# A change to a kernel

A Trainium2 kernel in raw Bass. Each change is traced through the code before it is run; then its result is given, and at the end why.

## The inputs

From the reference program:

~~~python
kernel_name = 'mk_decoder_postln_d2_seqx_r4_a55b09'
~~~

The reference program's inputs, by name, type and shape:

~~~text
x: float32 [4, 1024, 256]
ctx_1024: float32 [4, 77, 256]
L0_attn_rel_pos: float32 [1]
L0_attn_Wq: float32 [256, 256]
L0_attn_Wk: float32 [256, 256]
L0_attn_Wv: float32 [256, 256]
L0_attn_Wo: float32 [256, 256]
L0_xattn_W_out: float32 [256, 256]
L0_xattn_b_out: float32 [256]
L0_ffn_router_w: float32 [256, 64]
L0_ffn_router_b: float32 [64]
L0_ffn_w1: float32 [64, 256, 64]
L0_ffn_b1: float32 [64, 64]
L0_ffn_w2: float32 [64, 64, 256]
L0_ffn_b2: float32 [64, 256]
L0_ffn_sw1: float32 [2, 256, 512]
L0_ffn_sb1: float32 [2, 512]
L0_ffn_sw2: float32 [2, 512, 256]
L0_ffn_sb2: float32 [2, 256]
L1_attn_w_q: float32 [64, 256]
L1_attn_w_k: float32 [64, 256]
L1_attn_w_v: float32 [64, 256]
L1_attn_w_o: float32 [256, 64]
L1_attn_gate: float32 [1]
L1_attn_memory: float32 [64, 64]
L1_attn_memory_norm: float32 [64]
L1_xattn_W_q: float32 [256, 256]
L1_xattn_W_k: float32 [256, 256]
L1_xattn_W_v: float32 [256, 256]
L1_xattn_W_o: float32 [256, 256]
L1_xattn_b_o: float32 [256]
L1_ffn_router_w: float32 [8, 256]
L1_ffn_w_gate: float32 [8, 512, 256]
L1_ffn_w_up: float32 [8, 512, 256]
L1_ffn_w_down: float32 [8, 256, 512]
~~~

## The kernel

This version passes the check below. Parts that the changes do not touch are left out, as marked.

~~~python
from contextlib import ExitStack
import numpy as np
import concourse.bass as bass
from concourse import mybir
F32 = mybir.dt.float32
ALU = mybir.AluOpType
ACT = mybir.ActivationFunctionType
AX = mybir.AxisListType
P = 128
NB, SEQ, DM = 4, 1024, 256
NT = NB * SEQ
KC = DM // P
# ... lines 13 to 16 left out
RH, RD = 8, 32
MEM = 64
STEPS = SEQ // P
LN_EPS = 1e-5
CLIP = 1e-6
E0, H0, HS, ES = 64, 64, 512, 2
E1, H1, K1 = 8, 512, 2
CAP = NT + P
K0 = 8
R0 = 2 * P
PAIRS0 = (NT * K0 // R0 + E0) // 2
ROWS0 = 2 * PAIRS0 * R0
ROWS1 = NT * K1 // P + E1
ROW = DM + 4
# ... lines 31 to 40 left out
def take(nc, sems, name):
    sems.append(nc.alloc_semaphore(name))
    return sems[-1]
# ... lines 44 to 47 left out
        self.eng, self.sem, self.n = eng, sem, 0
# ... lines 49 to 55 left out
    order = []
    for n in range(STEPS + max(ahead for _, ahead, _ in sequence)):
        for stage, ahead, part in sequence:
# ... lines 59 to 86 left out
def attention_phase(nc, sems, layer, d, src, src_t, dst, dst_t, experts, prefetch, lists, listed=None, spare=None,
                    slots=None, weights=None, page_ends=None):
    first = layer == 0
    order = steady(SEQUENCE0 if first else SEQUENCE1)
    prep_jobs = [] if first else [(("key", b, 0), "narrow") for b in range(NB)]
    plan = Banks(prep_jobs + bank_jobs(order), {"wide": ["w"], "narrow": [0, 1, 2, 3]})
    score_scale = 1.0 if first else float(XD) ** -0.5
    E = experts
    TS = NB * P
    with ExitStack() as ctx:
        def sb(name, shape, dt=F32):
            return ctx.enter_context(nc.sbuf_tensor(f"{name}_{layer}", shape, dt))
        def sem(name):
            return take(nc, sems, f"{name}_{layer}")
        wide = ctx.enter_context(nc.psum_tensor(f"wide_{layer}", [P, 4, 512], F32))
        psum = {k: ctx.enter_context(nc.psum_tensor(f"bank{k}_{layer}", [P, 512], F32)) for k in range(4)}
        psum["w"] = wide
        ident = sb("ident", [P, P])
# ... lines 105 to 115 left out
        half = sb("half", [P, NB])
        eps = sb("eps", [P, NB])
# ... lines 118 to 123 left out
        stats = sb("stats", [P, 2, NB, 6])
        mv = sb("mv", [P, 2, NB, 2])
# ... lines 126 to 139 left out
            xt = sb("xt", [P, 2, KC, TS])
# ... lines 141 to 156 left out
            before = sb("before", [P, P])
# ... lines 158 to 162 left out
            base = sb("base", [P, E])
# ... lines 164 to 179 left out
            xt = sb("xt", [P, KC, TS])
# ... lines 181 to 191 left out
            before = sb("before", [P, P])
            ones_sq = sb("ones_sq", [P, P])
            list_at = sb("list_at", [P, E])
            dest = sb("dest", [P, NB, K1])
# ... lines 196 to 207 left out
            unit = sb("unit", [P, 1])
# ... lines 209 to 220 left out
        consts = sem("consts")
        ready = sem("ready")
# ... lines 223 to 226 left out
        xt_in = [sem(f"xt_in{k}") for k in range(2)] if first else None
        mv_done = [sem("mv1_done"), sem("mv2_done")]
        rstd = [sem("rstd1"), sem("rstd2")]
# ... lines 230 to 238 left out
        scattered = [sem(f"scattered{k}") for k in range(3 if first else 1)]
# ... lines 240 to 259 left out
        def blanks(i):
            most = [(NB * P * K0 * (n + 1) // R0 + E - 1) // 8 + 1 for n in range(STEPS)]
            return range(most[i - 1] if i else 0, most[i])
# ... lines 263 to 266 left out
        loads = [(ident[:], d["ident"]), (head_mask[:], d["head_mask"]), (causal[:], d["causal"]),
                 (wout[:], col(d["wout"])), (bout[:], d["bout"]), (router[:], col(d["router"])),
                 (ctx_t, d["ctx_t"].rearrange("b (c p) n -> p b c n", p=P))]
# ... lines 270 to 288 left out
        block = ctx.enter_context(nc.Block())
        @block.sync
        def _(sp):
            def load(i):
                span = slice(i * P, (i + 1) * P)
                sp.dma_start(x[:, i % 2], src[:, span, :].rearrange("b s n -> s b n")).then_inc(x_in[i % 2], 16)
# ... lines 295 to 310 left out
            for n in range(STEPS + 3):
# ... lines 312 to 321 left out
                if 0 <= i < STEPS:
# ... lines 323 to 333 left out
                    else:
                        sp.wait_ge(x2_done, NB * (i + 1))
                        sp.dma_start(out_rows[span], rows[:, :, 0, 0:DM]).then_inc(sent_rows, 16)
# ... lines 337 to 344 left out
            sp.wait_ge(sent_rows, 16 * STEPS)
            if first:
                sp.wait_ge(sent_cols, 64 * STEPS)
        @block.gpsimd
        def _(pool):
            step = Step(pool, pool_step)
            def norm_scale(which, i):
                var, mean = mv[:, which, :, 1], mv[:, which, :, 0]
                pool.wait_ge(mv_done[which], 2 * (i + 1))
# ... lines 354 to 356 left out
                nc.gpsimd.tensor_tensor(rs[:, which, 3], rs[:, which, 2], rs[:, which, 1], ALU.mult)\
                    .then_inc(rstd[which], 1)
            nc.gpsimd.memset(half[:], -0.5)
            nc.gpsimd.memset(minus[:], -1.0)
            nc.gpsimd.memset(eps[:], LN_EPS).then_inc(pool_ready, 1)
# ... lines 362 to 364 left out
            if not first:
                nc.gpsimd.memset(unit[:], 1.0).then_inc(pool_ready, 1)
                nc.gpsimd.memset(rows[:], 0.0).then_inc(pool_ready, 1)
            pool.wait_ge(pool_ready, POOL_READY - (2 if first else 0))
            pool.wait_ge(consts, 16 * len(loads))
# ... lines 370 to 373 left out
            for stage, i, part_no in order:
                if stage == "ln1":
                    norm_scale(0, i)
                    pool.wait_ge(x1_done, NB * (i + 1))
                    if i >= ahead:
                        emptied(pool, ("wout", i - ahead, 1))
                    nc.gpsimd.tensor_tensor(x1b[:, i % ahead], x[:, i % 2], bout[:].unsqueeze(1).broadcast_to([P, NB, DM]), ALU.add)\
                        .then_inc(x1b_done, 1)
                if stage == "ln2":
                    norm_scale(1, i)
                    if not first:
                        pool.wait_ge(x2_done, NB * (i + 1))
# ... lines 386 to 392 stand in the diff
                        for k in range(0, 5) if part_no == 0 else range(5, K0):
                            pool.indirect_dma_start(
                                out=lists, out_offset=bass.IndirectOffsetOnAxis(ap=slots[:, b, i, k:k + 1], axis=0),
                                in_=z2[i % 3][:, b, :], in_offset=None).then_inc(scattered[i % 3], 16)
                if stage == "rank" and not first:
                    pool.wait_ge(slot_done, i + 1)
                    pool.wait_ge(copy_done, i + 1)
                    for b in range(NB):
                        for k in range(K1):
                            at = b * K1 + k
                            pool.indirect_dma_start(
                                out=lists, out_offset=bass.IndirectOffsetOnAxis(ap=slot_u[:, at:at + 1], axis=0),
                                in_=rows[:, b, k, :], in_offset=None).then_inc(scattered[0], 16)
            if not first:
# ... lines 407 to 413 stand in the diff
                empties(nc.scalar.activation(out, in_, ACT.Copy), job)
            if not first:
                act.wait_ge(consts, 16 * len(loads))
                nc.scalar.activation(small[:, 0:1], gate[:], ACT.Exp, scale=-1.0).then_inc(gate_exp, 1)
            for job in order:
                stage, i, p = job
                pair = slice(2 * p, 2 * p + 2)
                if stage in ("v", "kt"):
                    ps = filled(act, job)
                    move((v if stage == "v" else kr)[:, pair], ps[:].rearrange("p (b n) -> p b n", b=2), job)
                if stage == "mix":
                    ps = filled(act, job)
                    move(ot[:, :, p * 2 * P:(p + 1) * 2 * P], ps[:].rearrange("p (c n) -> p c n", c=KC), job)
# ... lines 427 to 758 left out
        def _(pe):
# ... lines 760 to 785 left out
            for job in order:
# ... lines 787 to 969 left out
                if stage == "pv":
                    emptied(pe, ("sc", i, p))
                    for what in range(2):
                        for c in range(KC):
                            at = (what * KC + c) * P
# ... lines 975 to 1006 left out
                if stage == "cwt":
                    pe.wait_ge(cw_done, i + 1)
                    for b in range(NB):
                        ins = tr(out[0:E, toks(b)], cw[:, b], ident[:])
                    fills(ins, job)
                if stage == "b2":
                    emptied(pe, ("cwt", i, 0))
                    for bb in range(2):
                        ins = mm(out[:, bb * DM:(bb + 1) * DM], cwt[:, toks(2 * p + bb)], b2[:], start=True, stop=True)
                    fills(ins, job)
# ... lines 1017 to 1025 stand in the diff
        def sem(name):
# ... lines 1027 to 1041 stand in the diff
        plan_i = sb("plan_i", [1, P, 2], I32)
        x = sb("x", [P, NX, 2, 2, DM])
        xt = sb("xt", [P, 2, 2, KC, R0])
        w1s = sb("w1s", [P, NW, 2, KC, H0])
# ... lines 1046 to 1053 stand in the diff
        x_full = [sem(f"x_full{h}") for h in range(2)]
        xt_done = [sem(f"xt_done{h}") for h in range(2)]
        staged = sem("staged")
        h_full, h_done = sem("h_full"), sem("h_done")
# ... lines 1058 to 1117 stand in the diff
            def work(ins):
# ... lines 1119 to 1125 stand in the diff
                for h in range(2):
                    lanes = slice(h * H0, (h + 1) * H0)
                    e = dve.value_load(plan_i[0:1, j, h:h + 1], min_val=0, max_val=E0 - 1)
                    nc.vector.tensor_copy(w1s[:, j % NW, h], w1[:, :, bass.ds(e * H0, H0)]).then_inc(staged, 1)
# ... lines 1130 to 1186 stand in the diff
                pe.wait_ge(h_done, j + 1)
                for t in range(2):
                    for h in range(2):
                        lanes = slice(h * H0, (h + 1) * H0)
                        if j and t == 0:
                            pe.wait_ge(y_done[h], j)
                        ins = mm(yp[h][:, t * DM:(t + 1) * DM], ht[lanes, j % 2, t * P:(t + 1) * P],
# ... lines 1194 to 1358 stand in the diff
    LOOP = (ROWS1 - 2) // 2
    with ExitStack() as ctx:
        def sb(name, shape, dt=F32):
            return ctx.enter_context(nc.sbuf_tensor(f"d_{name}", shape, dt))
        def sem(name):
            return take(nc, sems, f"d_{name}")
        def bank(name):
            return ctx.enter_context(nc.psum_tensor(f"d_{name}", [P, 512], F32))
        gp, up = [bank(f"gp{k}") for k in range(2)], [bank(f"up{k}") for k in range(2)]
        xp, hp, yp, tp = bank("xp"), bank("hp"), bank("yp"), bank("tp")
        wd = sb("wd", [P, E1 * HC, DM])
        ident = sb("ident", [P, P])
        ones_sq = sb("ones_sq", [P, P])
        list_at = sb("list_at", [P, E1])
        tile_no = sb("tile_no", [P, ROWS1])
# ... lines 1374 to 1380 left out
        passed = sb("passed", [P, 2, ROWS1, E1])
# ... lines 1382 to 1385 left out
        xt = sb("xt", [P, 2, KC, P])
        gate = sb("gate", [P, 2, H1])
        h = sb("h", [P, 2, H1])
        ht = sb("ht", [P, 2, HC, P])
        y = sb("y", [P, 2, DM])
        dest = sb("dest", [P, 2], U32)
        weight = sb("weight", [P, 2])
        gspot = sb("gspot", [P, 2, 2])
        ready = sem("ready")
        seen = sem("seen")
        consts = sem("consts")
        total = sem("total")
        plan = sem("plan")
        filled = sem("filled")
        x_in = [sem(f"x_in{k}") for k in range(2)]
        x_full, xt_done = sem("x_full"), sem("xt_done")
        taken = sem("taken")
        g_full, u_full = sem("g_full"), sem("u_full")
        g_done, h_done = sem("g_done"), sem("h_done")
        h_full, ht_done = sem("h_full"), sem("ht_done")
        y_full, y_done = sem("y_full"), sem("y_done")
        sent = [sem(f"sent{k}") for k in range(2)]
        loads = [(wd[:], d["wd"].rearrange("(c p) n -> p c n", p=P)), (ident[:], d["ident"]),
                 (ones_sq[:], d["ones_sq"]), (list_at[:], d["list_at"]), (tile_no[:], d["tile_no"]),
                 (padding[:], d["padding"])]
        PLANNED = 12
        block = ctx.enter_context(nc.Block())
# ... lines 1413 to 1425 left out
            def load(k, span):
                at = sp.value_load(row_i[0:1, span], min_val=0, max_val=E1 * CAP + E1 * P - P)
                sp.dma_start(x[:, k], lists[bass.ds(at, P), :]).then_inc(x_in[k], 16)
# ... lines 1429 to 1448 left out
        def scalar_tile(act, T, k, first=False, last=False):
# ... lines 1450 to 1460 left out
        def _(act):
            act.wait_ge(x_full, 1)
            nc.scalar.activation(xt[:, 0], xp[:, 0:DM].rearrange("p (c n) -> p c n", c=KC), ACT.Copy)\
                .then_inc(xt_done, 1)
            scalar_tile(act, 0, 0, first=True)
            with act.Fori(0, LOOP) as i:
                for k in (1, 0):
                    scalar_tile(act, 2 * i + 2 - k, k)
            scalar_tile(act, ROWS1 - 1, 1, last=True)
# ... lines 1470 to 1487 left out
            def work(ins):
                step[0] += 1
                ins.then_inc(plan, 1)
                dve.wait_ge(plan, step[0])
# ... lines 1492 to 1530 left out
            def rows_in(k, n):
                pe.wait_ge(x_in[k], 16 * n + 16)
                for c in range(KC):
                    ins = tr(xp[:, c * P:(c + 1) * P], x[:, k, c * P:(c + 1) * P], ident[:])
                ins.then_inc(x_full, 1)
            def inward(T, k, at, first=False):
                e = pe.value_load(expert_i[0:1, at], min_val=0, max_val=E1 - 1)
                pe.wait_ge(xt_done, T + 1)
                if not first:
                    pe.wait_ge(h_done, T - 1)
                for out, w, full in ((gp, wg, g_full), (up, wu, u_full)):
                    for c in range(KC):
                        ins = mm(out[k][:], xt[:, k, c], w[:, c, bass.ds(e * H1, H1)], start=c == 0, stop=c == KC - 1)
                    ins.then_inc(full, 1)
# ... lines 1545 to 1551 left out
            def outward(T, k, at):
                e = pe.value_load(expert_i[0:1, at], min_val=0, max_val=E1 - 1)
                pe.wait_ge(ht_done, T + 1)
                pe.wait_ge(y_done, T)
                for c in range(HC):
                    ins = mm(yp[:, 0:DM], ht[:, k, c], wd_flat[:, bass.ds(e * (HC * DM) + c * DM, DM)],
                             start=c == 0, stop=c == HC - 1)
                ins.then_inc(y_full, 1)
# ... lines 1560 to 1575 left out
def final_phase(nc, sems, src, results, out_rows):
    with ExitStack() as ctx:
        def sb(name, shape):
            return ctx.enter_context(nc.sbuf_tensor(f"f_{name}", shape, F32))
        def sem(name):
            return take(nc, sems, f"f_{name}")
        R = 4
        x = sb("x", [P, R, SUB, DM])
        y = sb("y", [P, R, K1, SUB, DM])
        stats = sb("stats", [P, SUB, 6])
        mv = sb("mv", [P, SUB, 4])
        half = sb("half", [P, 1])
        eps = sb("eps", [P, 1])
        loaded = [sem(f"loaded{k}") for k in range(R)]
        ready = sem("ready")
        chain = sem("chain")
        mv_done, ve_done, rstd = sem("mv_done"), sem("ve_done"), sem("rstd")
        out_done, sent = sem("out_done"), [sem(f"sent{k}") for k in range(R)]
        block = ctx.enter_context(nc.Block())
# ... lines 1595 to 1597 left out
        def _(sp):
            for T in range(TILES):
                k = T % R
                if T >= R:
                    sp.wait_ge(sent[k], 16 * (T // R))
                sp.dma_start(x[:, k], tiled(src[T * TOK:(T + 1) * TOK, :])).then_inc(loaded[k], 16)
                for c in range(K1):
                    at = c * NT + T * TOK
                    sp.dma_start(y[:, k, c], tiled(results[at:at + TOK, :])).then_inc(loaded[k], 16)
        @block.scalar
        def _(act):
            for T in range(TILES):
                act.wait_ge(out_done, T + 1)
                act.dma_start(tiled(out_rows[T * TOK:(T + 1) * TOK, :]), x[:, T % R]).then_inc(sent[T % R], 16)
            for k in range(R):
                act.wait_ge(sent[k], 16 * (TILES // R))
        @block.gpsimd
        def _(pool):
            nc.gpsimd.memset(half[:], -0.5)
            nc.gpsimd.memset(eps[:], LN_EPS).then_inc(ready, 1)
            pool.wait_ge(ready, 1)
            for T in range(TILES):
                pool.wait_ge(mv_done, T + 1)
                nc.gpsimd.tensor_tensor(mv[:, :, 2], mv[:, :, 1], eps[:].broadcast_to([P, SUB]), ALU.add)\
                    .then_inc(ve_done, 1)
                pool.wait_ge(ve_done, T + 1)
                nc.gpsimd.tensor_tensor(mv[:, :, 3], mv[:, :, 2], half[:].broadcast_to([P, SUB]), ALU.pow)\
                    .then_inc(rstd, 1)
        @block.vector
        def _(dve):
            n = 0
            for T in range(TILES):
# ... lines 1630 to 1642 left out
                ins.then_inc(mv_done, 1)
                dve.wait_ge(rstd, T + 1)
# ... lines 1645 to 1647 left out
                ins.then_inc(out_done, 1)
def decoder(nc, a, out):
    def scratch(name, shape):
        return nc.dram_tensor(name, shape, F32, kind="Internal").ap()
    res1, res1_t = scratch("res1", [NT, DM]), scratch("res1_t", [DM, NT])
    lists0, results0 = scratch("lists0", [ROWS0, DM]), scratch("results0", [ROWS0, DM])
    mid = scratch("mid", [NT, DM])
    res2 = scratch("res2", [NT, DM])
    lists = scratch("lists", [E1 * CAP + E1 * P, ROW])
    results = scratch("results", [K1 * NT + 2 * E1 * P, DM])
# ... lines 1658 to 1667 left out
    with ExitStack() as ctx:
        big = ctx.enter_context(nc.sbuf_tensor("big", [P, 4 * 4096], F32))
        sems = []
        def end_phase():
            nc.clear_and_free_semaphores(sems)
            nc.all_engine_barrier()
            sems.clear()
        w_in = ctx.enter_context(nc.semaphore("w_in"))
        listed = ctx.enter_context(nc.sbuf_tensor("listed", [P, E1], F32))
        page_ends0 = ctx.enter_context(nc.sbuf_tensor("page_ends0", [P, STEPS, E0], F32))
        slots0 = ctx.enter_context(nc.sbuf_tensor("slots0", [P, NB, STEPS, K0], mybir.dt.uint32))
        weights0 = ctx.enter_context(nc.sbuf_tensor("weights0", [P, NB, STEPS, K0], F32))
        halves = [big[:, n * 8192:(n + 1) * 8192] for n in range(2)]
        as_cols = [t.rearrange("p (c n) -> p c n", c=KC) for t in halves]
        def load_layer0(sp):
            sp.dma_start(as_cols[0], a["L0_w1"].rearrange("(c p) n -> p c n", p=P)).then_inc(w_in, 16)
        def load_layer1(sp):
            for t, name in zip(as_cols, ("L1_wg", "L1_wu")):
                sp.dma_start(t, a[name].rearrange("(c p) n -> p c n", p=P)).then_inc(w_in, 16)
# ... lines 1687 to 1697 stand in the diff
        end_phase()
        gated_phase(nc, sems, dict(wd=a["L1_wd"], **{k: a[k] for k in ("ident", "ones_sq", "list_at", "tile_no",
                                                                       "padding")}),
                    as_cols[0], as_cols[1], w_in, lists, listed[:], results)
        end_phase()
        final_phase(nc, sems, res2, results, out)
def shape_constants():
    gamma = 1.0 - 2.0 ** (-5.0 - np.arange(RH))
    at = np.arange(P)
    diff = at[None, :] - at[:, None]
# ... lines 1708 to 1722 left out
        "tile_no": np.broadcast_to(np.arange(ROWS1), (P, ROWS1)),
# ... lines 1724 to 1762 left out
~~~

## The check

Each version is built for the chip and then run in the instruction-level simulator with its race detector on. The run must end, and the outputs must be finite and agree with the reference within bounds. A version can fail by a data race, a semaphore race, a deadlock, NaN or inf, wrong values, a read of memory that it has not written, or a refusal by the build. The simulator fills memory that was never written with NaN and refuses most reads of bytes that still belong to an earlier tile.

## Change 1, to the kernel above

~~~diff
--- before.py
+++ after.py
@@ -386,7 +386,7 @@
                         nc.gpsimd.tensor_tensor(rows[:, :, 1, 0:DM], rows[:, :, 0, 0:DM],
                                                 unit[:].unsqueeze(1).broadcast_to([P, NB, DM]), ALU.mult)\
                             .then_inc(copy_done, 1)
-                if stage == "put":
+                if stage == "put" and i < STEPS - 1:
                     pool.wait_ge(slot_done, i + 1)
                     pool.wait_ge(blank[i], 16 * len(blanks(i)))
                     for b in range(NB):
@@ -407,7 +407,8 @@
                 pool.wait_ge(scattered[0], 16 * NB * K1 * STEPS)
             else:
                 for k in range(3):
-                    pool.wait_ge(scattered[k], 16 * NB * K0 * len(range(k, STEPS, 3)))
+                    pool.wait_ge(scattered[k], 16 * NB * K0 * len(range(k, STEPS - 1, 3)))
+                pool.wait_ge(blank[STEPS - 1], 16 * len(blanks(STEPS - 1)))
         @block.scalar
         def _(act):
             def move(out, in_, job):
@@ -1017,9 +1018,46 @@
 TOK = 512
 SUB = TOK // P
 TILES = NT // TOK
-def expert_phase(nc, sems, d, w1, w_in, lists, page_ends, results):
+UNITS = ES * HS // P
+TOTAL = STEPS * UNITS
+PAGES_OF_STEP = [(NB * P * K0 * (s + 1)) // R0 + E0 - 1 for s in range(STEPS)]
+def feed_order():
+    begun = (PAGES_OF_STEP[0] + 1) // 2
+    order, unit, eighth = [], [0], [0]
+    def units(n):
+        for _ in range(n):
+            if unit[0] <= TOTAL:
+                order.append(("unit", unit[0]))
+                if unit[0] and unit[0] % UNITS == 0:
+                    order.append(("base", unit[0] // UNITS - 1))
+                unit[0] += 1
+    def sums(n):
+        for _ in range(n):
+            if eighth[0] < STEPS * K0 and ("base", eighth[0] // K0) in order:
+                order.append(("sum", eighth[0]))
+                if eighth[0] >= K0 and eighth[0] % K0 == 4:
+                    order.append(("norm", eighth[0] // K0 - 1))
+                eighth[0] += 1
+    units(13)
+    for j in range(PAIRS0):
+        order.append(("pair", j))
+        if j < begun:
+            units(1 if j % 6 == 5 else 0)
+        else:
+            units((j - begun + 1) * 3 // 4 - (j - begun) * 3 // 4)
+        if j >= begun + 2:
+            sums(1)
+    while unit[0] <= TOTAL:
+        units(1)
+        sums(1)
+    sums(STEPS * K0)
+    order.append(("norm", STEPS - 1))
+    return order
+def feed_phase(nc, sems, d, w1, w_in, lists, page_ends, results, slots, weights, last_x2, last_slots, src, src_t, dst,
+               spare):
     I32 = mybir.dt.int32
-    PAIRS, NX, NW, NY = PAIRS0, 3, 3, 3
+    PAIRS, NX, NW, NY, NG, NA = PAIRS0, 3, 3, 2, 4, 3
+    order = feed_order()
     with ExitStack() as ctx:
         def sb(name, shape, dt=F32):
             return ctx.enter_context(nc.sbuf_tensor(f"e_{name}", shape, dt))
@@ -1027,15 +1065,18 @@
             return take(nc, sems, f"e_{name}")
         def bank(name):
             return ctx.enter_context(nc.psum_tensor(f"e_{name}", [P, 512], F32))
-        xp = [[bank(f"xp{h}{k}") for k in range(2)] for h in range(2)]
-        hp = [bank(f"hp{k}") for k in range(2)]
+        xp = [bank(f"xp{h}") for h in range(2)]
+        hp = bank("hp")
         yp = [bank(f"yp{h}") for h in range(2)]
+        sp_h = bank("sp_h")
+        sp_y = [bank(f"sp_y{k}") for k in range(2)]
+        picked = spare[:, 0:NG * NB * DM].rearrange("p (g b n) -> p g b n", g=NG, b=NB)
+        acc = [spare[:, n:n + NB * DM].rearrange("p (b n) -> p b n", b=NB) for n in (4096, 5120, 7168)]
         ident = sb("ident", [P, P])
         tile_no = sb("tile_no", [P, NB * K1])
         w2 = sb("w2", [P, E0, DM + 1])
         b1 = sb("b1", [P, 2, E0 // 2])
         number = sb("number", [P, 2])
-        passed = sb("passed", [P, 2, STEPS * E0])
         sums = sb("sums", [P, 2])
         of_page_i = sb("of_page_i", [P, 2, 2], I32)
         of_page = sb("of_page", [P, 2])
@@ -1046,8 +1087,19 @@
         w2s = sb("w2s", [P, NW, DM + 1])
         ht = sb("ht", [P, 2, R0])
         y = sb("y", [P, NY, 2, 2, DM])
-        consts = sem("consts")
+        passed = y[:].rearrange("p a b c n -> p (a b c n)")[:, 0:2 * STEPS * E0].rearrange("p (h n) -> p h n", h=2)
+        sw1 = sb("sw1", [P, KC, ES * HS])
+        sw2 = sb("sw2", [P, UNITS, DM])
+        sb1 = sb("sb1", [P, UNITS])
+        sx = sb("sx", [P, 2, KC, NB * P])
+        sh = sb("sh", [P, 2, NB * P])
+        half = sb("half", [P, NB])
+        eps = sb("eps", [P, NB])
+        stats = sb("stats", [P, NB, 6])
+        mv = sb("mv", [P, 2, NB, 4])
+        consts, consts2 = sem("consts"), sem("consts2")
         w2_in = sem("w2_in")
+        put = sem("put")
         plan = sem("plan")
         turned = sem("turned")
         x_in = [sem(f"x_in{n}") for n in range(NX)]
@@ -1058,60 +1110,151 @@
         y_full = sem("y_full")
         y_done = [sem(f"y_done{h}") for h in range(2)]
         sent = [sem(f"sent{n}") for n in range(NY)]
-        loads = [(ident[:], d["ident"]), (tile_no[:], d["tile_no"].rearrange("p b k -> p (b k)"))]
+        sx_in = [sem(f"sx_in{k}") for k in range(2)]
+        acc_first = [sem(f"acc_first{k}") for k in range(NA)]
+        acc_in = [sem(f"acc_in{k}") for k in range(NA)]
+        sh_full, sh_done = sem("sh_full"), sem("sh_done")
+        sy_full, sy_used = sem("sy_full"), sem("sy_used")
+        got = [sem(f"got{g}") for g in range(NG)]
+        summed = sem("summed")
+        stats_done, mv_done, ve_done, rstd = sem("stats_done"), sem("mv_done"), sem("ve_done"), sem("rstd")
+        out_done = sem("out_done")
+        stored = [sem(f"stored{k}") for k in range(NA)]
+        ready = sem("ready")
+        loads = [(sw1[:, :, e * HS:(e + 1) * HS], d["sw1"][e].rearrange("(c p) n -> p c n", p=P)) for e in range(ES)]
+        loads += [(sw2[:], d["sw2"].rearrange("e (c p) n -> p (e c) n", p=P)), (sb1[:], d["sb1"])]
+        loads2 = [(ident[:], d["ident"]), (tile_no[:], d["tile_no"].rearrange("p b k -> p (b k)"))]
         for h in range(2):
             for q in range(2):
-                loads.append((b1[h * H0:(h + 1) * H0, q], d["b1"][q * H0:(q + 1) * H0, :]))
+                loads2.append((b1[h * H0:(h + 1) * H0, q], d["b1"][q * H0:(q + 1) * H0, :]))
         PLANNED = 7
+        by_step = src.rearrange("(b s) n -> s b n", b=NB)
+        out_by_step = dst.rearrange("(b s) n -> s b n", b=NB)
         block = ctx.enter_context(nc.Block())
         def rows_of(dram, at):
             return dram[at * R0:(at + 1) * R0, :].rearrange("(p t) n -> p t n", t=2)
         @block.sync
         def _(sp):
-            for a, b in loads:
-                sp.dma_start(a, b).then_inc(consts, 16)
-            for h in range(2):
-                sp.dma_start(w2[h * H0:(h + 1) * H0, :, 0:DM], d["w2"].rearrange("(e p) n -> p e n", p=H0))\
-                    .then_inc(w2_in, 16)
-            for j in range(PAIRS):
+            def load_shared(s):
+                for b in range(NB):
+                    at = b * SEQ + s * P
+                    sp.dma_start(sx[:, s % 2, :, b * P:(b + 1) * P],
+                                 src_t[:, at:at + P].rearrange("(c p) n -> p c n", p=P)).then_inc(sx_in[s % 2], 16)
+            def load_pair(j):
                 if j >= NX:
                     for h in range(2):
                         sp.wait_ge(x_full[h], j - NX + 1)
                 for h in range(2):
                     sp.dma_start(x[:, j % NX, h], rows_of(lists, 2 * j + h)).then_inc(x_in[j % NX], 16)
+            def store_pair(j):
+                for h in range(2):
+                    sp.wait_ge(y_done[h], j + 1)
+                    sp.dma_start(rows_of(results, 2 * j + h), y[:, j % NY, h]).then_inc(sent[j % NY], 16)
+            load_shared(0)
+            for a, b in loads:
+                sp.dma_start(a, b).then_inc(consts, 16)
+            for a, b in loads2:
+                sp.dma_start(a, b).then_inc(consts2, 16)
+            for s in range(NA):
+                sp.dma_start(acc[s], by_step[s * P:(s + 1) * P]).then_inc(acc_first[s], 16)
+            load_shared(1)
+            for h in range(2):
+                sp.dma_start(w2[h * H0:(h + 1) * H0, :, 0:DM], d["w2"].rearrange("(e p) n -> p e n", p=H0))\
+                    .then_inc(w2_in, 16)
+            shared = 2
+            sp.wait_ge(put, 16 * NB * K0)
+            for j in range(NX):
+                load_pair(j)
+            for kind, n in order:
+                if kind == "pair":
+                    if n + NX < PAIRS:
+                        load_pair(n + NX)
+                    if n:
+                        store_pair(n - 1)
+                if kind == "unit" and n and n % UNITS == 0 and shared < STEPS:
+                    sp.wait_ge(sh_full, n)
+                    load_shared(shared)
+                    shared += 1
+            store_pair(PAIRS - 1)
+            for n in range(NY):
+                sp.wait_ge(sent[n], 32 * len(range(n, PAIRS, NY)))
         @block.gpsimd
         def _(pool):
-            for j in range(PAIRS):
-                for h in range(2):
-                    pool.wait_ge(y_done[h], j + 1)
-                    pool.dma_start(rows_of(results, 2 * j + h), y[:, j % NY, h]).then_inc(sent[j % NY], 16)
-            for n in range(NY):
-                pool.wait_ge(sent[n], 32 * ((PAIRS - 1 - n) // NY + 1))
+            for b in range(NB):
+                for k in range(K0):
+                    pool.indirect_dma_start(
+                        out=lists, out_offset=bass.IndirectOffsetOnAxis(ap=last_slots[:, b, k:k + 1], axis=0),
+                        in_=last_x2[:, b, :], in_offset=None).then_inc(put, 16)
+            nc.gpsimd.memset(half[:], -0.5)
+            nc.gpsimd.memset(eps[:], LN_EPS).then_inc(ready, 1)
+            pool.wait_ge(ready, 1)
+            def scale(s):
+                pool.wait_ge(mv_done, s + 1)
+                nc.gpsimd.tensor_tensor(mv[:, s % 2, :, 2], mv[:, s % 2, :, 1], eps[:], ALU.add).then_inc(ve_done, 1)
+                pool.wait_ge(ve_done, s + 1)
+                nc.gpsimd.tensor_tensor(mv[:, s % 2, :, 3], mv[:, s % 2, :, 2], half[:], ALU.pow).then_inc(rstd, 1)
+            def store(s):
+                pool.wait_ge(out_done, s + 1)
+                pool.dma_start(out_by_step[s * P:(s + 1) * P], acc[s % NA]).then_inc(stored[s % NA], 16)
+            def load_base(s):
+                pool.wait_ge(stored[s % NA], 16 * (s // NA))
+                pool.dma_start(acc[s % NA], by_step[s * P:(s + 1) * P]).then_inc(acc_in[s % NA], 16)
+            for c in range(STEPS * K0):
+                s, k = c // K0, c % K0
+                if k == 0:
+                    for n in range(NY):
+                        pool.wait_ge(sent[n], 32 * len(range(n, (PAGES_OF_STEP[s] + 1) // 2, NY)))
+                if s >= 1 and k == 4:
+                    scale(s - 1)
+                if s >= 2 and k == 1:
+                    store(s - 2)
+                if s >= 2 and k == 3 and s - 2 + NA < STEPS:
+                    load_base(s - 2 + NA)
+                if c >= NG:
+                    pool.wait_ge(summed, c - NG + 1)
+                for b in range(NB):
+                    pool.indirect_dma_start(
+                        out=picked[:, c % NG, b, :], out_offset=None,
+                        in_=results[0:(PAGES_OF_STEP[s] + 1) // 2 * 2 * R0, :],
+                        in_offset=bass.IndirectOffsetOnAxis(ap=slots[:, b, s, k:k + 1], axis=0)).then_inc(got[c % NG], 16)
+            store(STEPS - 2)
+            scale(STEPS - 1)
+            store(STEPS - 1)
+            for k in range(NA):
+                pool.wait_ge(stored[k], 16 * len(range(k, STEPS, NA)))
         def turn_out(move, eng, h, j):
             eng.wait_ge(x_full[h], j + 1)
             move(xt[:, j % 2, h].rearrange("p c (t n) -> p t c n", t=2),
-                 xp[h][j % 2][:].rearrange("p (t c n) -> p t c n", t=2, c=KC)).then_inc(xt_done[h], 1)
+                 xp[h][:].rearrange("p (t c n) -> p t c n", t=2, c=KC)).then_inc(xt_done[h], 1)
         @block.scalar
         def _(act):
             def move(out, in_):
                 return nc.scalar.activation(out, in_, ACT.Copy)
             def rows_out(j):
                 if j >= NY:
-                    act.wait_ge(sent[j % NY], 32 * ((j - NY) // NY + 1))
+                    act.wait_ge(sent[j % NY], 32 * (j // NY))
                 for h in range(2):
                     act.wait_ge(y_full, 2 * j + h + 1)
                     move(y[:, j % NY, h], yp[h][:].rearrange("p (t n) -> p t n", t=2)).then_inc(y_done[h], 1)
-            turn_out(move, act, 1, 0)
-            for j in range(PAIRS):
-                if j + 1 < PAIRS:
-                    turn_out(move, act, 1, j + 1)
-                act.wait_ge(h_full, j + 1)
-                act.wait_ge(staged, 4 * (j + 1))
-                nc.scalar.activation(ht[:, j % 2], hp[j % 2][:, 0:R0], ACT.Silu, bias=w2s[:, j % NW, DM:DM + 1])\
-                    .then_inc(h_done, 1)
-                if j:
-                    rows_out(j - 1)
-            rows_out(PAIRS - 1)
+            act.wait_ge(consts, 16 * len(loads))
+            for kind, n in order:
+                if kind == "unit" and n < TOTAL:
+                    act.wait_ge(sh_full, n + 1)
+                    nc.scalar.activation(sh[:, n % 2], sp_h[:], ACT.Silu, bias=sb1[:, n % UNITS:n % UNITS + 1])\
+                        .then_inc(sh_done, 1)
+                if kind == "pair":
+                    if n == 0:
+                        turn_out(move, act, 1, 0)
+                    if n + 1 < PAIRS:
+                        turn_out(move, act, 1, n + 1)
+                    act.wait_ge(h_full, n + 1)
+                    act.wait_ge(staged, 4 * (n + 1))
+                    nc.scalar.activation(ht[:, n % 2], hp[:, 0:R0], ACT.Silu, bias=w2s[:, n % NW, DM:DM + 1])\
+                        .then_inc(h_done, 1)
+                    if n:
+                        rows_out(n - 1)
+                    if n == PAIRS - 1:
+                        rows_out(n)
         @block.vector
         def _(dve):
             step = [0]
@@ -1119,7 +1262,6 @@
                 step[0] += 1
                 ins.then_inc(plan, 1)
                 dve.wait_ge(plan, step[0])
-            w1_flat = w1.rearrange("p c (e n) -> p c e n", n=H0)
             def stage(j):
                 if j >= NW:
                     dve.wait_ge(y_full, 2 * (j - NW) + 2)
@@ -1130,57 +1272,94 @@
                     nc.vector.tensor_copy(w2s[lanes, j % NW],
                                           w2[lanes].rearrange("p e n -> p (e n)")[:, bass.ds(e * (DM + 1), DM + 1)])\
                         .then_inc(staged, 1)
-            dve.wait_ge(consts, 16 * len(loads))
+            dve.wait_ge(consts2, 16 * len(loads2))
             nc.vector.tensor_scalar(number[:, 0:1], tile_no[:, 0:1], 2.0, None, ALU.mult)
             work(nc.vector.tensor_scalar(number[:, 1:2], tile_no[:, 0:1], 2.0, 1.0, ALU.mult, ALU.add))
             ends = page_ends[:].rearrange("p s e -> p (s e)")
             for h in range(2):
                 ins = nc.vector.tensor_scalar(passed[:, h], ends, number[:, h:h + 1], None, ALU.is_le)
             work(ins)
-            work(nc.vector.tensor_reduce(sums[:], passed[:], AX.X, ALU.add))
+            work(nc.vector.tensor_reduce(sums[:], passed, AX.X, ALU.add))
             work(nc.vector.tensor_copy(of_page_i[:, 0], sums[:]))
             work(nc.vector.tensor_scalar(of_page_i[:, 1], of_page_i[:, 0], E0 - 1, None, ALU.bitwise_and))
             work(nc.vector.tensor_copy(of_page[:], of_page_i[:, 1]))
             dve.wait_ge(turned, 1)
-            work(nc.vector.tensor_copy(plan_i[:], hp[0][0:1, 0:2 * P].rearrange("p (h n) -> p n h", h=2)))
+            work(nc.vector.tensor_copy(plan_i[:], hp[0:1, 0:2 * P].rearrange("p (h n) -> p n h", h=2)))
             assert step[0] == PLANNED, step
-            dve.wait_ge(w2_in, 32)
-            nc.vector.tensor_copy(w2[:].rearrange("p (g q) n -> p q g n", q=2)[:, :, :, DM], b1[:]).then_inc(plan, 1)
-            dve.wait_ge(plan, PLANNED + 1)
-            dve.wait_ge(w_in, 16)
-            stage(0)
-            turn_out(nc.vector.tensor_copy, dve, 0, 0)
-            for j in range(1, PAIRS):
-                stage(j)
-                turn_out(nc.vector.tensor_copy, dve, 0, j)
+            def begin():
+                dve.wait_ge(w2_in, 32)
+                nc.vector.tensor_copy(w2[:].rearrange("p (g q) n -> p q g n", q=2)[:, :, :, DM], b1[:]).then_inc(plan, 1)
+                dve.wait_ge(plan, PLANNED + 1)
+                dve.wait_ge(w_in, 16)
+                stage(0)
+                turn_out(nc.vector.tensor_copy, dve, 0, 0)
+            for kind, n in order:
+                if kind == "pair":
+                    if n == 0:
+                        begin()
+                    if n + 1 < PAIRS:
+                        turn_out(nc.vector.tensor_copy, dve, 0, n + 1)
+                        stage(n + 1)
+                if kind == "base":
+                    dve.wait_ge(acc_in[n % NA] if n >= NA else acc_first[n], 16 * max(n // NA, 1))
+                    dve.wait_ge(sy_full, n + 1)
+                    for k in range(2):
+                        pair = slice(2 * k, 2 * k + 2)
+                        ins = nc.vector.tensor_tensor(acc[n % NA][:, pair], sp_y[k][:].rearrange("p (b n) -> p b n", b=2),
+                                                      acc[n % NA][:, pair], ALU.add)
+                    ins.then_inc(sy_used, 1)
+                if kind == "sum":
+                    s, k = n // K0, n % K0
+                    dve.wait_ge(sy_used, s + 1)
+                    if n:
+                        dve.wait_ge(summed, n)
+                    dve.wait_ge(got[n % NG], 16 * NB * (n // NG + 1))
+                    for b in range(NB):
+                        ins = nc.vector.scalar_tensor_tensor(out=acc[s % NA][:, b], in0=picked[:, n % NG, b],
+                                                             scalar=weights[:, b, s, k:k + 1], in1=acc[s % NA][:, b],
+                                                             op0=ALU.mult, op1=ALU.add)
+                    ins.then_inc(summed, 1)
+                    if k == K0 - 1:
+                        dve.wait_ge(summed, n + 1)
+                        if s:
+                            dve.wait_ge(mv_done, s)
+                        for b in range(NB):
+                            ins = nc.vector.bn_stats(stats[:, b], acc[s % NA][:, b])
+                        ins.then_inc(stats_done, 1)
+                        dve.wait_ge(stats_done, s + 1)
+                        if s >= 2:
+                            dve.wait_ge(out_done, s - 1)
+                        for b in range(NB):
+                            ins = nc.vector.bn_aggr(mv[:, s % 2, b, 0:2], stats[:, b])
+                        ins.then_inc(mv_done, 1)
+                if kind == "norm":
+                    dve.wait_ge(rstd, n + 1)
+                    for b in range(NB):
+                        ins = nc.vector.tensor_scalar(acc[n % NA][:, b], acc[n % NA][:, b], mv[:, n % 2, b, 0:1],
+                                                      mv[:, n % 2, b, 3:4], ALU.subtract, ALU.mult)
+                    ins.then_inc(out_done, 1)
         @block.tensor
         def _(pe):
             mm, tr = nc.tensor.matmul, nc.tensor.transpose
-            pe.wait_ge(consts, 16 * len(loads))
-            pe.wait_ge(plan, PLANNED - 1)
-            for h in range(2):
-                ins = tr(hp[0][0:1, h * P:(h + 1) * P], of_page[:, h:h + 1], ident[:])
-            ins.then_inc(turned, 1)
-            pe.wait_ge(plan, PLANNED)
             def rows_in(j):
                 pe.wait_ge(x_in[j % NX], 32 * (j // NX + 1))
                 for h in range(2):
-                    if j >= 2:
-                        pe.wait_ge(xt_done[h], j - 1)
+                    if j:
+                        pe.wait_ge(xt_done[h], j)
                     for t in range(2):
                         for c in range(KC):
-                            ins = tr(xp[h][j % 2][:, (t * KC + c) * P:(t * KC + c + 1) * P],
+                            ins = tr(xp[h][:, (t * KC + c) * P:(t * KC + c + 1) * P],
                                      x[:, j % NX, h, t, c * P:(c + 1) * P], ident[:])
                     ins.then_inc(x_full[h], 1)
             def inward(j):
                 pe.wait_ge(staged, 4 * (j + 1))
                 for h in range(2):
                     pe.wait_ge(xt_done[h], j + 1)
-                if j >= 2:
-                    pe.wait_ge(h_done, j - 1)
+                if j:
+                    pe.wait_ge(h_done, j)
                 for c in range(KC):
                     for h in range(2):
-                        ins = mm(hp[j % 2][h * H0:(h + 1) * H0, 0:R0], w1s[:, j % NW, h, c], xt[:, j % 2, h, c],
+                        ins = mm(hp[h * H0:(h + 1) * H0, 0:R0], w1s[:, j % NW, h, c], xt[:, j % 2, h, c],
                                  start=c == 0, stop=c == KC - 1)
                 ins.then_inc(h_full, 1)
             def outward(j):
@@ -1194,165 +1373,48 @@
                                  w2s[lanes, j % NW, 0:DM], start=True, stop=True)
                         if t:
                             ins.then_inc(y_full, 1)
-            rows_in(0)
-            for j in range(PAIRS):
-                if j + 1 < PAIRS:
-                    rows_in(j + 1)
-                inward(j)
-                if j:
-                    outward(j - 1)
-            outward(PAIRS - 1)
-def combine_phase(nc, sems, d, src, src_t, results, slots, weights, dst):
-    CH = ES * HS // P
-    with ExitStack() as ctx:
-        def sb(name, shape):
-            return ctx.enter_context(nc.sbuf_tensor(f"b_{name}", shape, F32))
-        def sem(name):
-            return take(nc, sems, f"b_{name}")
-        hp = [ctx.enter_context(nc.psum_tensor(f"b_hp{k}", [P, 512], F32)) for k in range(4)]
-        yp = [ctx.enter_context(nc.psum_tensor(f"b_yp{k}", [P, 512], F32)) for k in range(4)]
-        sw1 = sb("sw1", [P, KC, ES * HS])
-        sw2 = sb("sw2", [P, CH, DM])
-        sb1 = sb("sb1", [P, CH])
-        half = sb("half", [P, SUB])
-        eps = sb("eps", [P, SUB])
-        xt = sb("xt", [P, 2, KC, TOK])
-        xr = sb("xr", [P, 2, SUB, DM])
-        h = sb("h", [P, 4, TOK])
-        picked = sb("picked", [P, 2, SUB, K0, DM])
-        acc = sb("acc", [P, SUB, DM])
-        stats = sb("stats", [P, SUB, 6])
-        mv = sb("mv", [P, SUB, 4])
-        out = sb("out", [P, 2, SUB, DM])
-        consts = sem("consts")
-        xt_in = [sem(f"xt_in{k}") for k in range(2)]
-        row_in = [sem(f"row_in{k}") for k in range(2)]
-        got = [sem(f"got{k}") for k in range(2)]
-        h_full, h_done, h_used = sem("h_full"), sem("h_done"), sem("h_used")
-        y_full, y_used = sem("y_full"), sem("y_used")
-        summed = sem("summed")
-        mv_done, ve_done, rstd = sem("mv_done"), sem("ve_done"), sem("rstd")
-        out_done = sem("out_done")
-        sent = [sem(f"sent{k}") for k in range(2)]
-        ready = sem("ready")
-        loads = [(sw1[:, :, e * HS:(e + 1) * HS], d["sw1"][e].rearrange("(c p) n -> p c n", p=P)) for e in range(ES)]
-        loads += [(sw2[:], d["sw2"].rearrange("e (c p) n -> p (e c) n", p=P)), (sb1[:], d["sb1"])]
-        block = ctx.enter_context(nc.Block())
-        @block.sync
-        def _(sp):
-            def load(T):
-                k, span = T % 2, slice(T * TOK, (T + 1) * TOK)
-                sp.dma_start(xt[:, k], src_t[:, span].rearrange("(c p) n -> p c n", p=P)).then_inc(xt_in[k], 16)
-                sp.dma_start(xr[:, k], src[span, :].rearrange("(t p) n -> p t n", p=P)).then_inc(row_in[k], 16)
-            load(0)
-            for a, b in loads:
-                sp.dma_start(a, b).then_inc(consts, 16)
-            load(1)
-            for T in range(TILES):
-                sp.wait_ge(out_done, T + 1)
-                sp.dma_start(dst[T * TOK:(T + 1) * TOK, :].rearrange("(t p) n -> p t n", p=P), out[:, T % 2])\
-                    .then_inc(sent[T % 2], 16)
-                if T + 2 < TILES:
-                    sp.wait_ge(y_full, T + 1)
-                    load(T + 2)
-            for k in range(2):
-                sp.wait_ge(sent[k], 16 * TILES // 2)
-        @block.gpsimd
-        def _(pool):
-            def pick(T):
-                if T >= 2:
-                    pool.wait_ge(summed, (T - 1) * (K0 + 1))
-                for k in range(K0):
-                    for t in range(SUB):
-                        b, i = T // 2, (T % 2) * SUB + t
-                        pool.indirect_dma_start(
-                            out=picked[:, T % 2, t, k, :], out_offset=None, in_=results,
-                            in_offset=bass.IndirectOffsetOnAxis(ap=slots[:, b, i, k:k + 1], axis=0))\
-                            .then_inc(got[T % 2], 16)
-            nc.gpsimd.memset(half[:], -0.5)
-            nc.gpsimd.memset(eps[:], LN_EPS).then_inc(ready, 1)
-            pool.wait_ge(ready, 1)
-            pick(0)
-            for T in range(TILES):
-                if T + 1 < TILES:
-                    pick(T + 1)
-                pool.wait_ge(mv_done, T + 1)
-                nc.gpsimd.tensor_tensor(mv[:, :, 2], mv[:, :, 1], eps[:], ALU.add).then_inc(ve_done, 1)
-                pool.wait_ge(ve_done, T + 1)
-                nc.gpsimd.tensor_tensor(mv[:, :, 3], mv[:, :, 2], half[:], ALU.pow).then_inc(rstd, 1)
-        @block.scalar
-        def _(act):
-            act.wait_ge(consts, 16 * len(loads))
-            for T in range(TILES):
-                for u in range(CH):
-                    act.wait_ge(h_full, T * CH + u + 1)
-                    if T * CH + u >= 4:
-                        act.wait_ge(h_used, T * CH + u - 3)
-                    nc.scalar.activation(h[:, u % 4], hp[u % 4][:], ACT.Silu, bias=sb1[:, u:u + 1]).then_inc(h_done, 1)
-        @block.vector
-        def _(dve):
-            for T in range(TILES):
-                k = T % 2
-                dve.wait_ge(row_in[k], 16 * (T // 2 + 1))
-                dve.wait_ge(y_full, T + 1)
-                for t in range(SUB):
-                    ins = nc.vector.tensor_tensor(acc[:, t], yp[t][:, 0:DM], xr[:, k, t], ALU.add)
-                ins.then_inc(y_used, 1)
-                dve.wait_ge(y_used, T + 1)
-                dve.wait_ge(got[k], 16 * SUB * K0 * (T // 2 + 1))
-                for n in range(K0):
-                    for t in range(SUB):
-                        b, i = T // 2, (T % 2) * SUB + t
-                        ins = nc.vector.scalar_tensor_tensor(out=acc[:, t], in0=picked[:, k, t, n],
-                                                             scalar=weights[:, b, i, n:n + 1], in1=acc[:, t],
-                                                             op0=ALU.mult, op1=ALU.add)
-                    ins.then_inc(summed, 1)
-                    dve.wait_ge(summed, T * (K0 + 1) + n + 1)
-                for t in range(SUB):
-                    ins = nc.vector.bn_stats(stats[:, t], acc[:, t])
-                ins.then_inc(summed, 1)
-                dve.wait_ge(summed, (T + 1) * (K0 + 1))
-                if T:
-                    dve.wait_ge(rstd, T)
-                    dve.wait_ge(out_done, T)
-                for t in range(SUB):
-                    ins = nc.vector.bn_aggr(mv[:, t, 0:2], stats[:, t])
-                ins.then_inc(mv_done, 1)
-                dve.wait_ge(rstd, T + 1)
-                if T >= 2:
-                    dve.wait_ge(sent[k], 16 * (T // 2))
-                for t in range(SUB):
-                    ins = nc.vector.tensor_scalar(out[:, k, t], acc[:, t], mv[:, t, 0:1], mv[:, t, 3:4],
-                                                  ALU.subtract, ALU.mult)
-                ins.then_inc(out_done, 1)
-                dve.wait_ge(out_done, T + 1)
-        @block.tensor
-        def _(pe):
-            mm = nc.tensor.matmul
+            def shared_in(n):
+                s, u = n // UNITS, n % UNITS
+                if u == 0:
+                    pe.wait_ge(sx_in[s % 2], 64 * (s // 2 + 1))
+                if n:
+                    pe.wait_ge(sh_done, n)
+                for c in range(KC):
+                    ins = mm(sp_h[:], sw1[:, c, u * P:(u + 1) * P], sx[:, s % 2, c], start=c == 0, stop=c == KC - 1)
+                ins.then_inc(sh_full, 1)
+            def shared_out(n):
+                s, u = n // UNITS, n % UNITS
+                pe.wait_ge(sh_done, n + 1)
+                if u == 0 and s:
+                    pe.wait_ge(sy_used, s)
+                for b in range(NB):
+                    ins = mm(sp_y[b // 2][:, b % 2 * DM:(b % 2 + 1) * DM], sh[:, n % 2, b * P:(b + 1) * P], sw2[:, u],
+                             start=u == 0 and b % 2 == 0, stop=u == UNITS - 1, skip_group_check=True)
+                if u == UNITS - 1:
+                    ins.then_inc(sy_full, 1)
+            pe.wait_ge(consts2, 16 * len(loads2))
+            pe.wait_ge(plan, PLANNED - 1)
+            for h in range(2):
+                ins = tr(hp[0:1, h * P:(h + 1) * P], of_page[:, h:h + 1], ident[:])
+            ins.then_inc(turned, 1)
             pe.wait_ge(consts, 16 * len(loads))
-            def hidden(T, u):
-                if T * CH + u >= 4:
-                    pe.wait_ge(h_done, T * CH + u - 3)
-                for c in range(KC):
-                    ins = mm(hp[u % 4][:], sw1[:, c, u * P:(u + 1) * P], xt[:, T % 2, c], start=c == 0, stop=c == KC - 1)
-                ins.then_inc(h_full, 1)
-            def outward(T, u):
-                pe.wait_ge(h_done, T * CH + u + 1)
-                if u == 0 and T:
-                    pe.wait_ge(y_used, T)
-                for t in range(SUB):
-                    ins = mm(yp[t][:, 0:DM], h[:, u % 4, t * P:(t + 1) * P], sw2[:, u], start=u == 0, stop=u == CH - 1)
-                    if t == SUB - 2 and u == CH - 1:
-                        ins.then_inc(h_used, 1)
-                ins.then_inc(y_full if u == CH - 1 else h_used, 1)
-            LAG = 2
-            for T in range(TILES):
-                pe.wait_ge(xt_in[T % 2], 16 * (T // 2 + 1))
-                for u in range(CH + LAG):
-                    if u < CH:
-                        hidden(T, u)
-                    if u >= LAG:
-                        outward(T, u - LAG)
+            for kind, n in order:
+                if kind == "unit":
+                    if n < TOTAL:
+                        shared_in(n)
+                    if n:
+                        shared_out(n - 1)
+                if kind == "pair":
+                    if n == 0:
+                        pe.wait_ge(plan, PLANNED)
+                        rows_in(0)
+                    if n + 1 < PAIRS:
+                        rows_in(n + 1)
+                    inward(n)
+                    if n:
+                        outward(n - 1)
+                    if n == PAIRS - 1:
+                        outward(n)
 def gated_phase(nc, sems, d, wg, wu, w_in, lists, listed, results):
     HC = H1 // P
     I32, U32 = mybir.dt.int32, mybir.dt.uint32
@@ -1687,11 +1749,10 @@
         attention_phase(nc, sems, 0, layer0, a["x"], a["x_t"], res1, res1_t, E0, load_layer0, lists0, None, halves[1],
                         slots0, weights0, page_ends0)
         end_phase()
-        expert_phase(nc, sems, dict(w2=a["L0_w2"], b1=a["L0_b1"], ident=a["ident"], tile_no=a["dest"]), as_cols[0],
-                     w_in, lists0, page_ends0, results0)
-        end_phase()
-        combine_phase(nc, sems, dict(sw1=a["L0_sw1"], sw2=a["L0_sw2"], sb1=a["L0_sb1"]), res1, res1_t, results0, slots0,
-                      weights0, mid)
+        last_x2 = halves[1][:, 6144:7168].rearrange("p (b n) -> p b n", b=NB)
+        feed_phase(nc, sems, dict(w2=a["L0_w2"], b1=a["L0_b1"], ident=a["ident"], tile_no=a["dest"], sw1=a["L0_sw1"],
+                                  sw2=a["L0_sw2"], sb1=a["L0_sb1"]), as_cols[0], w_in, lists0, page_ends0, results0,
+                   slots0, weights0, last_x2, slots0[:, :, STEPS - 1], res1, res1_t, mid, halves[1])
         end_phase()
         attention_phase(nc, sems, 1, layer1, mid.rearrange("(b s) n -> b s n", b=NB), None, res2, None, E1, load_layer1,
                         lists, listed[:])
~~~

### Trace

1. The diff, in order.
   - Attention phase, layer 0: the `put` of step 7 goes, the end counts of `scattered` shrink, and a wait on `blank[7]` is added.
   - New `feed_order`.
   - `expert_phase` and `combine_phase` become `feed_phase`. `xp` and `hp` are single banks, `NY` is 2, and there are banks `sp_h` and `sp_y[2]`. `picked` and `acc[3]` lie in `spare`, and `passed` lies in `y`.
   - SP loads and stores. Pool scatters step 7, gathers, scales and stores `acc`. ACT and DVE walk `order`, and so does PE, with `shared_in` and `shared_out`.
   - The call passes `last_x2 = halves[1][:, 6144:7168]`.

2. End of attention. `range(k, STEPS - 1, 3)` gives 3, 2, 2 trips, for steps 0,3,6 / 1,4 / 2,5. Step 7 would have used `scattered[1]`, so the counts match the remaining increments. The wait on `blank[7]` replaces the one inside the removed `put`. The slots of step 7 lose their waiter in Pool and are next read after `end_phase()` with its barrier. The placing of `z2[1]` is in left-out lines; `z2[7 % 3]` is the buffer meant, and no printed line contradicts column 6144.

3. Space. Outer tensors: 65536 + 32 + 2048 + 1024 + 1024 = 69664 bytes. Feed: `w2` 65792, `x` 12288, `xt`, `y`, `sw1`, `sw2`, `sx` 8192 each, `sh` 4096, `w2s` 3084, `w1s` 3072, `ht` 2048, `plan_i` 1024, small ones about 1130. The total is about 203200 of about 212,800, so it fits. PSUM: 2 + 1 + 2 + 1 + 2 = 8 banks, exactly the eight.

4. Overlays. `picked` takes columns 0 to 4095 of `spare`; `acc` takes 4096, 5120 and 7168, each 1024 wide. `last_x2` is 6144 to 7167, touched by none, so the early `acc_first` loads do not meet the scatter. `passed` uses 1024 of the 2048 floats in `y`. ACT first writes `y` after `y_full`, which needs `staged`, which follows the planned reduction on DVE. Closed.

5. The order by numbers. `PAIRS0` is 96, `UNITS` 8, `TOTAL` 64, `begun` 40. Units 0..12 come first, with base 0 after unit 8. Units 13..18 fall in pairs 5 to 35. From pair 40 on the last unit is 18 + (j-39)*3//4, reaching 60 at pair 95. Sums start at pair 42, so sum 8s is at pair 42+8s. For s=6, pair 90: 18 + 38 = 56, and base 6 comes after unit 56 just before the sum. Units 61..64 follow the pairs; base 7 precedes sum 56. Norm s-1 follows sum 8s+4, and norm 7 is last.

6. Can DVE at a base wait for a Pool load that waits for a later sum? Base 3 is at pair 58 with sums 0..15 done. `load_base(3)` is at c=19, reached after the c=18 wait `summed >= 15`; it needs `stored[0] >= 16` from `store(0)` at c=17, needing norm 0, which followed sum 12. Base 4 is at pair 69 after 27 sums; Pool at c=27 has needed only `summed >= 23`. Base 5: 37 sums, c=35 needs 31. Base 6: 48 sums, c=43. Base 7: 56 sums, c=51. No cycle. The `acc_in` values are 16,16,16,32,32 for steps 3..7, and the waits `16 * max(n // NA, 1)` agree.

7. Pool against the pair stores. Step s waits for the first 40+8s pairs. Pair 39+8s is stored by SP at pair 40+8s, while DVE first needs the gather at pair 42+8s. For s=7 all 96 pairs are needed; SP issues `store_pair(95)` after its loop, which has no wait left since `shared` became 8 at unit 48. The gather reads `results[0:(40+8s)*512]`, disjoint from later stores. Page bound: 4096(s+1) rows plus partial pages of 64 experts gives at most 16(s+1)+63 pages, matching.

8. Is `sent` ambiguous with two slots? Pair j on `sent[j%2]` is stored after ACT waited `32 * (j // 2)`, the full completion of every earlier pair of that slot. Thresholds are therefore met only by the intended DMAs. The Trainium skill, DMA: Bandwidth & Descriptors, warns that two DMAs sharing a semaphore can satisfy a partial count; here the two halves of a pair are always waited together.

9. Single banks. `rows_in(j)` waits `xt_done[h] >= j`, and `inward(j)` waits `h_done >= j`. At pair n PE runs `rows_in(n+1)`, `inward(n)`, `outward(n-1)`. DVE's `turn_out(n+1)` needs only the first; `stage(n+1)` needs `outward(n-2)` from pair n-1. `xt[j%2]` is overwritten after `x_full`, following `inward(j-2)` on PE. The skill page on TensorE states matmuls complete in program order, so that increment covers it. `ht` and `sh` are covered likewise: `shared_in(n)` follows `shared_out(n-2)`. The plan read of `hp` is ordered before pair 0 by `plan >= 7`.

10. The shared accumulation. At u=0, `start` is set for b=0 and b=2. The PSUM page says this clears the whole bank's bits, so b=1 and b=3 on columns 256..511 overwrite, and u=1..7 add. No second start falls between. The next step's u=0 waits `sy_used >= s`, and DVE issues that base after unit 8s without needing PE's next unit. `sx` is reloaded at `sh_full >= 8(s-1)`, with 64 per load matching four DMAs.

11. Sums and norms. Sum n waits `summed >= n`, closing the read-after-write on `acc`; `got` gives 64 per use, and a slot is refilled only after `summed >= c-3`. `stats` is rewritten after `mv_done >= s`. `mv[:, s%2]` is rewritten after `out_done >= s-1`. Pool's scale of s waits `mv_done >= s+1`, behind that. The last trip: store 6, scale 7, norm 7, store 7, then `stored` 48, 48, 32, matching 3, 3, 2 stores.

12. Addresses and first loads. `by_step` rows are `b*SEQ + s*P + p`, the same as the removed tile formula. `put >= 512` covers all 32 scatters before any list load. `consts` covers `sw1`, `sw2`, `sb1`; `consts2` counts six loads. GpSimd touches only SBUF.

13. No fault follows from the printed lines. The riskiest new access is Pool's reload of `acc[s % 3]` under DVE's base, closed by `pool.wait_ge(stored[s % NA], 16 * (s // NA))` and the `acc_in` wait. The remaining doubt is the unseen place of `z2[1]`. The forecast is a pass.

Verdict before the run: it passes the check (chance of passing: 83 in 100).

### Result

The version passed the check. It also gave the right result on a Trainium2 chip.

## Why change 1 passed

A near version deadlocked:

~~~text
DeadlockException: Deadlock detected!
simulate(): machine quiescent with 22 timeline(s) still parked — deadlock:
  Core 0: DVE waits for an instruction of its own.
  The program has branches, so an instruction said to be still to come may never run.
  Core 0: DVE is stuck at I-14825 (EventSemaphore, just before kernel.py:1318): e_sy_used (Sem133) is 4 and must be >= 5. DVE I-15058 (TensorTensor, kernel.py
~~~

From that version to this one:

~~~diff
--- before.py
+++ after.py
@@ -1034,5 +1034,5 @@
     def sums(n):
         for _ in range(n):
-            if eighth[0] < STEPS * K0:
+            if eighth[0] < STEPS * K0 and ("base", eighth[0] // K0) in order:
                 order.append(("sum", eighth[0]))
                 if eighth[0] >= K0 and eighth[0] % K0 == 4:
@@ -1045,5 +1045,5 @@
             units(1 if j % 6 == 5 else 0)
         else:
-            units((j - begun + 1) * 4 // 7 - (j - begun) * 4 // 7)
+            units((j - begun + 1) * 3 // 4 - (j - begun) * 3 // 4)
         if j >= begun + 2:
             sums(1)
~~~

The place most likely to break is DVE's own queue. A `sum` waits `dve.wait_ge(sy_used, s + 1)`, and only the DVE `base` of step s raises `sy_used` to that value, so in `feed_order` base s must come before sum 8s. The test `("base", eighth[0] // K0) in order` keeps it so.

In the near version the last unit at pair j was 18 + (j-39)*4//7. Sum 32 (step 4) fell at pair 74, where the last unit was 38, while base 4 needs unit 40. This matches the message: DVE waits for an instruction of its own, `e_sy_used` is 4 and must be >= 5, and the `TensorTensor` that it names as still to come is of the kind that a base issues.

With `* 3 // 4` the last unit at pair 90 is 56, so base 6 comes just before sum 48. The rate alone does not cover step 7. After pair 95, sums 54 and 55 follow units 61 and 62, and an unguarded sum 56 would follow unit 63, before unit 64 brings base 7 (not run). The guard holds sum 56 back. The rule comes from the code and is confirmed by the message: a wait cannot be met by a later instruction of the same in-order queue.

The trace in hindsight. The forecast was right. Step 5 decided it, with base 6 after unit 56 at pair 90; step 6 rightly closed the Pool cycle for bases 3 to 7. Step 5's "base 7 precedes sum 56" is true, but it was stated without the guard that makes it so, and step 13 named the `acc` reload as the riskiest access instead of this order. Step 2's place of `z2[1]` rested on left-out lines; the pass, with right values from `last_x2`, settles that doubt. The simulator raised nothing against the single-bank and `acc` reuse of steps 6 and 9, and the chip run gave the right result.

To carry over. When one schedule list interleaves producers and consumers on one in-order engine, check that each wait's producer stands earlier in the list for every step, the tail after the main loop included. A rate that fits the middle steps can still fail there.
